# A change to a kernel

A Trainium2 kernel in raw Bass. Each change is traced through the code before it is run; then its result is given, and at the end why.

## The inputs

From the reference program:

~~~python
kernel_name = 'mk_xattn_ffn_d1_seqx_r4_2a9f97'
~~~

The reference program's inputs, by name, type and shape:

~~~text
x: float32 [4, 512, 512]
ctx_512: float32 [4, 512, 128]
L0_xattn_Wq: float32 [128, 128]
L0_xattn_Wk: float32 [128, 128]
L0_xattn_gamma_raw: float32 []
L0_ffn_router_w: float32 [8, 512]
L0_ffn_gate_w: float32 [8, 512, 352]
L0_ffn_up_w: float32 [8, 512, 352]
L0_ffn_down_w: float32 [8, 352, 512]
L0_ffn_s_gate_w: float32 [512, 704]
L0_ffn_s_gate_b: float32 [704]
L0_ffn_s_up_w: float32 [512, 704]
L0_ffn_s_up_b: float32 [704]
L0_ffn_s_down_w: float32 [704, 512]
L0_ffn_s_down_b: float32 [512]
~~~

## The kernel

This version passes the check below. Parts that the changes do not touch are left out, as marked.

~~~python
from contextlib import ExitStack
import concourse.bass as bass
from concourse import mybir
F32 = mybir.dt.float32
F16 = mybir.dt.float16
I32 = mybir.dt.int32
U32 = mybir.dt.uint32
ALU = mybir.AluOpType
ACT = mybir.ActivationFunctionType
AX = mybir.AxisListType
P = 128
NB, S, D = 4, 512, 512
TB = S // P
NT = NB * TB
T = NB * S
C = 128
KD = D // P
E, TOPK = 8, 2
I = 352
SI = 704
HEADS = 4
EPS = 1e-5
KTH = int(S * 0.3)
WIN = 8
MIDDLE = KTH - WIN / 2 - 0.5
PROBES = 4
MAX_ACT_TILES = 3
START_Z = 0.52
SLOPE = 185.0
UNIT = 2.0 ** -10
WIDE = 9.0e-4
HALF_BITS = 0x1FBD1DF5
XS, WS, HS = 16.0, 64.0, 4.0
XW = XS * WS
HW = HS * WS
DOWN_ROWS = [0, 128, I - P]
DOWN_ZERO = [0, 0, 2 * P - (I - P)]
SH_ROWS = [0, 128, 256, 384, 512, SI - P]
SH_TAIL = SI - 5 * P
SH_ZERO = [0, 0, 0, 0, 0, P - SH_TAIL]
DC, SC = len(DOWN_ROWS), len(SH_ROWS)
GU = 2 * I
GU_HI, GU_LO = 0, KD * GU
DN_HI, DN_LO = 2 * KD * GU, 2 * KD * GU + DC * D
EW = DN_LO + DC * D
SH = (E - 2) * EW
SG_HI, SG_LO = SH, SH + KD * 2 * SI
SD_HI, SD_LO = SH + 2 * KD * 2 * SI, SH + 2 * KD * 2 * SI + SC * D
BLOCKS = T * TOPK // P + E - 1
SURE = 33
HEAD_BLOCKS = 21
GROUP = 8
TABLE_AT = {3: (0, 8), 4: (8, 16), 5: (16, 2 * NT)}
PLACES = 4
AT_BANK = [2, 3, 0, 1]
CONTEXT_AT, PROJ_AT = 2, 3
DUMMY = T
BCOLS = BLOCKS + BLOCKS % 2
ROW = 2 * D + 4
# ... lines 60 to 66 left out
        rows = [SH_ROWS[q]] if q < SC - 1 else [SI - SH_TAIL, SI - SH_TAIL]
# ... lines 68 to 75 left out
UNITS = weight_units()
EARLY = 2 * KD
PER_EXPERT = KD + DC
RANKED = EARLY + SC
SECOND = RANKED + PER_EXPERT
LATE = RANKED + (E - 2) * PER_EXPERT
LAST = LATE + PER_EXPERT
def act_tiles(b):
    return MAX_ACT_TILES if b == 1 else 2
def counts_before(b):
    return PROBES * sum(act_tiles(i) for i in range(b))
SUMMED = 2
X_STEPS = 2 * TB + 1
PE_LOWS = range(KD, 2 * KD)
LOW_PARTS = 2 * len(PE_LOWS)
def lows_done(n):
    return n - len(PE_LOWS)
FIRST_AT = [0, 2, 2, 2, 1, 1]
FIRST_LOW = [0, 0, 2, 2, 0, 2]
SECOND_AT = [2, 2, 2, 0]
BLOCK_UNITS = 2
AHEAD = sum(FIRST_AT) - PER_EXPERT
assert sum(FIRST_LOW) + 1 == PER_EXPERT
assert AHEAD + sum(SECOND_AT) + BLOCK_UNITS * HEAD_BLOCKS == len(UNITS) - SECOND
assert all(AHEAD + sum(SECOND_AT) + BLOCK_UNITS * min(4 * r - 1, HEAD_BLOCKS) >= PER_EXPERT * r for r in range(1, E))
def place_of(n):
    return (n - RANKED) % PLACES
def stage_counts():
    at, out = [0] * PLACES, []
    for n, (src, *_) in enumerate(UNITS):
        if n < RANKED:
            out.append(16 * len(src))
        else:
            at[place_of(n)] += 16 * len(src)
            out.append(at[place_of(n)])
    return out
STAGED = stage_counts()
def build(nc, x, ctx_in, wq, wk, gamma, router, gate, up, down, s_gate, s_gate_b, s_up, s_up_b, s_down, s_down_b,
          out, xn_dram):
    es = ExitStack()
    def sb(name, shape, dt=F32):
        return es.enter_context(nc.sbuf_tensor(name, shape, dt))
    def sem(name):
        return es.enter_context(nc.semaphore(name))
    def staged(n):
        cols = UNITS[n][3]
        if n < RANKED:
            at = 3 * EW + 2 * SI * n
            return W[:, at:at + 2 * cols].bitcast(F32), d_early[n]
        place = place_of(n)
        if place < 2:
            return stage[:, place, 0:cols], d_stage[place]
        return simf[:, (place - 2) * SI:(place - 2) * SI + cols], d_stage[place]
    dram = {"gate": gate, "up": up, "down": down, "s_gate": s_gate, "s_up": s_up, "s_down": s_down}
    W = sb("W", [P, E * EW], F16)
# ... lines 131 to 179 left out
    zeros16 = ylast[:, 0, :].bitcast(F16)
# ... lines 181 to 197 left out
    def rv(at, n):
        return rt[:, at:at + n]
# ... lines 200 to 248 left out
    bank = [es.enter_context(nc.psum_tensor(f"bank{i}", [P, 512], F32)) for i in range(8)]
# ... lines 250 to 275 left out
    s_xsum = sem("s_xsum")
    s_sigA = sem("s_sigA")
    s_A = sem("s_A")
    s_AT = sem("s_AT")
# ... lines 280 to 296 left out
    s_yps = sem("s_yps")
    s_y = sem("s_y")
    s_ehi = sem("s_ehi")
    s_key = sem("s_key")
    s_order = sem("s_order")
    s_whi = sem("s_whi")
    s_wloD = sem("s_wloD")
    s_lowps = sem("s_lowps")
    s_wloA = sem("s_wloA")
    s_cnt = sem("s_cnt")
    s_probe = sem("s_probe")
    s_xnD = sem("s_xnD")
    s_nrm = sem("s_nrm")
    s_xhi = sem("s_xhi")
    s_x2hi = sem("s_x2hi")
    s_top2 = sem("s_top2")
    s_wt = sem("s_wt")
    s_sel = sem("s_sel")
    s_rank = sem("s_rank")
# ... lines 316 to 332 left out
    def normalised(b, t):
        if b == 0:
            return (s_xn, t + 1) if t < 2 else (s_xnD, t - 1)
        return s_xn, TB * b + t - 1
    block = es.enter_context(nc.Block())
    N_CONST = 12
# ... lines 339 to 343 left out
        def load(n):
            place, loaded = staged(n)
            at = 0
            if n == RANKED - 1:
                for half, (name, _, row, col, cols) in enumerate(UNITS[n][0]):
                    sp.dma_start(place[half * SH_TAIL:(half + 1) * SH_TAIL, 0:cols], dram[name][row:row + SH_TAIL, :]).then_inc(loaded, 16)
                return
            for name, _, row, col, cols in UNITS[n][0]:
                sp.dma_start(place[:, at:at + cols], dram[name][row:row + P, col:col + cols]).then_inc(loaded, 16)
                at += cols
        def load_x(b):
            if b > 1:
                sp.wait_ge(s_xnT, TB * (b - 1))
                for t in range(TB):
                    sp.wait_ge(d_xn[t], 16 * (b - 1))
            sp.dma_start(xs[b % 2][:, :, :], x[b].rearrange("(t p) d -> p t d", p=P)).then_inc(d_x[b % 2], 16)
# ... lines 360 to 373 left out
        def load_ranked(n, expert):
            last = n - PLACES
            if last >= RANKED:
                sp.wait_ge(s_wloD, lows_done(last + 1))
            place, loaded = staged(n)
            at = 0
            for name, _, row, _, cols in UNITS[n][0]:
                src = dram[name][bass.ds(expert, 1), row:row + P, :].rearrange("o p i -> p (o i)")
                sp.dma_start(place[:, at:at + cols], src).then_inc(loaded, 16)
                at += cols
        def load_context(b):
            sp.wait_ge(s_sim, TB * b)
            sp.dma_start(kT[:, :].rearrange("p (t c) -> p t c", t=TB), ctx_in[b].rearrange("(t p) c -> p t c", p=P)).then_inc(d_ctx, 16)
# ... lines 387 to 414 left out
    def _(pool):
        chain = [0]
        def link(ins):
            chain[0] += 1
            ins.then_inc(s_pool, 1)
            pool.wait_ge(s_pool, chain[0])
# ... lines 421 to 425 left out
        pool.tensor_copy(ident16[:, :], ident[:, :]).then_inc(s_const, 1)
        pool.iota(rank8[:, :], [[1, 8]], base=1, channel_multiplier=0, allow_small_or_imprecise_dtypes=True).then_inc(s_const, 1)
        pool.memset(pw[:, 1, :], -0.5)
        for b in range(2):
            dve_tiles = TB - act_tiles(b)
            pool.memset(target[:, b, 0:dve_tiles], MIDDLE)
            last = pool.memset(target[:, b, dve_tiles:TB], 2 * MIDDLE - S)
        last.then_inc(s_const, 1)
        pool.wait_ge(s_const, 4)
        pool.memset(tail_lo[0:P - SH_TAIL, :], 0.0)
        link(pool.memset(hS[0:P - SH_TAIL, 1, SC - 1, :], 0.0))
        link(pool.memset(hS[32:33, 1, SC - 1, :], 1.0))
        pool.memset(hS[0:1, 1, SC - 1, :], 1.0).then_inc(s_const, 1)
        def power(n):
            pool.wait_ge(s_var, n + 1)
            pool.tensor_tensor(rstd[:, :], pw[:, 0, :], pw[:, 1, :], ALU.pow).then_inc(s_rstd, 1)
        def add_shared(b, t, src):
            g = TB * b + t
            pool.wait_ge(s_y, g + 1)
            pool.wait_ge(d_x1, 16 * TB * (b + 1))
            pool.dma_start(out[g * P:(g + 1) * P, :], src, accum_op=ALU.add).then_inc(d_y[t], 16)
        def routing_constants():
            link(pool.memset(upper, 1.0))
            pool.memset(ones16, 1.0)
            pool.affine_select(out=upper, in_=upper, compare_op=ALU.is_gt, fill=0.0, base=0, pattern=[[1, P]],
                               channel_multiplier=-1).then_inc(s_const, 1)
            pool.wait_ge(s_A, NT)
            pool.iota(io8, [[1, E]], base=0, channel_multiplier=0, allow_small_or_imprecise_dtypes=True).then_inc(s_const, 1)
            pool.iota(k128, [[P, 16]], base=0, channel_multiplier=0, allow_small_or_imprecise_dtypes=True).then_inc(s_const, 1)
            pool.iota(iota, [[1, P]], base=0, channel_multiplier=0, allow_small_or_imprecise_dtypes=True).then_inc(s_const, 1)
            pool.iota(tokn.rearrange("p (g k) -> p g k", k=2), [[P, NT], [0, 2]], base=1, channel_multiplier=1, allow_small_or_imprecise_dtypes=True).then_inc(s_const, 1)
            pool.iota(dumf, [[0, 1]], base=DUMMY + 1, channel_multiplier=1, allow_small_or_imprecise_dtypes=True).then_inc(s_const, 1)
            pool.wait_ge(s_badr, NB)
            pool.wait_ge(s_const, N_CONST - 3)
            pool.tensor_copy(iota16, iota).then_inc(s_const, 1)
        for b in range(NB):
            power(2 * b)
            pool.wait_ge(s_bad, b + 1)
            pool.partition_all_reduce(bad[:, 1:2], bad[:, 0:1], P, bass.bass_isa.ReduceOp.max).then_inc(s_badr, 1)
            power(2 * b + 1)
            if b == NB - 1:
                routing_constants()
            if b:
                for t in range(TB):
                    add_shared(b - 1, t, ys[:, t, :])
        def gather(j, p):
            link2(pool.tensor_copy(gidx[:, p:p + 1], idx[:, bass.ds(j, 1)]), s_gi, j + 1)
            pool.indirect_dma_start(out=xrow[p][:, :], out_offset=None, in_=xn_dram,
                                    in_offset=bass.IndirectOffsetOnAxis(ap=gidx[:, p:p + 1], axis=0)).then_inc(d_xg[p], 16)
        def scatter(j, m, p):
            link2(pool.tensor_copy(sidx[:, p:p + 1], idx[:, bass.ds(j, 1)]), s_si, j + 1)
            if isinstance(j, int) and j == 0:
                for i in range(TB):
                    pool.wait_ge(d_y[i], 16 * NB)
            pool.wait_ge(s_y2, j + 1)
            if not (isinstance(j, int) and j == 0):
                pool.wait_ge(d_sc[1 - p], 16 * (m + 1) if p else 16 * m)
            pool.sem_inc(s_held, 1)
            pool.indirect_dma_start(out=out, out_offset=bass.IndirectOffsetOnAxis(ap=sidx[:, p:p + 1], axis=0),
                                    in_=y2[:, p, :], in_offset=None, compute_op=ALU.add).then_inc(d_sc[p], 16)
        def link2(ins, s, v):
            ins.then_inc(s, 1)
            pool.wait_ge(s, v)
            pool.sem_inc(s_held, 1)
# ... lines 490 to 499 left out
        gather(2, 0)
        def step(j, m, p, fetch=True, alone=False, ends=False):
            if fetch:
                pool.wait_ge(s_x2, j + 2)
                gather(j + 3, 1 - p)
            if isinstance(j, int) and j == 0:
                add_shared(NB - 1, TB - 1, ylasts[TB - 1])
            elif not alone:
                scatter(j - 1, m if p else m - 1, 1 - p)
        def close(j):
            scatter(j, j // 2, j % 2)
        def finish(j):
            for i in range(2):
                pool.wait_ge(d_sc[i], 16 * ((j + 2 - i) // 2))
                pool.wait_ge(d_xg[i], 16 * ((min(j + 3, BLOCKS - 1) + 2 - i) // 2))
        run_blocks(pool, used, step, close, finish)
    @block.scalar
    def _(act):
        loads = iter(range(EARLY, len(UNITS)))
        def split_hi(n):
            src, hi, lo, cols, zero = UNITS[n]
            if n == LATE:
                act.wait_ge(s_gu, NB * SC)
            if n == LAST:
                act.wait_ge(s_yps, NT)
            place, loaded = staged(n)
            act.wait_ge(loaded, STAGED[n])
            act.activation(W[:, hi:hi + cols], place, ACT.Copy, scale=WS).then_inc(s_whi, 1)
        def split_some(k):
            for _ in range(k):
                split_hi(next(loads))
        act.wait_ge(s_wT, 1)
        act.activation(wqk[:, :], bank[0][:, 0:C], ACT.Copy).then_inc(s_wTc, 1)
        def early_hi(n):
            src, hi, lo, cols, zero = UNITS[n]
            place, loaded = staged(n)
            act.wait_ge(loaded, STAGED[n])
            act.activation(W[:, hi:hi + cols], place, ACT.Copy, scale=WS).then_inc(s_ehi, 1)
        def round_low(f):
            act.wait_ge(s_lowps, f + 1)
            lo = UNITS[PE_LOWS[f // 2]][2] + (f % 2) * (SI // 2)
            act.activation(W[:, lo:lo + SI // 2], bank[4 + f % 4][:, 0:SI // 2], ACT.Copy, scale=WS).then_inc(s_wloA, 1)
        def small_inputs():
            act.wait_ge(s_wT, 2)
            act.activation(rwT[:, :, 0:E], bank[2][:, 0:KD * E].rearrange("p (c e) -> p c e", c=KD), ACT.Copy, scale=WS).then_inc(s_wTc, 1)
            act.wait_ge(d_in, 16 * (3 + 2 * SC))
            act.wait_ge(s_const, 5)
            act.activation(tail_lo[0:1, :], ysh[0:1, 1, :], ACT.Copy, scale=HW).then_inc(s_wTc, 1)
            act.activation(gam[:, 1:2], gam[:, 0:1], ACT.Sigmoid).then_inc(s_gam, 1)
        def context_T(b):
            act.wait_ge(s_cT, 2 * b + 1)
            act.activation(qT[:, :], bank[0][:, :], ACT.Copy).then_inc(s_cTc, 1)
        def proj(b):
            act.wait_ge(s_cT, 2 * b + 2)
            act.activation(kT[:, :], bank[1][:, :], ACT.Copy).then_inc(s_cTc, 1)
        def scores(b, t):
            g = TB * b + t
            act.wait_ge(s_sim, g + 1)
            if b:
                act.wait_ge(s_AT, TB * b)
                act.wait_ge(s_x1, TB * (b - 1) + t + 1)
            act.activation(sim[:, t, :], bank[t % 2][:, :], ACT.Copy, scale=UNIT).then_inc(s_simc, 1)
        def sig_scores(b, t):
            g = TB * b + t
            act.wait_ge(s_simc, g + 1)
            if b:
                act.wait_ge(s_A, g - TB + 1)
            act.activation(sigs[t], sim[:, t, :], ACT.Sigmoid, scale=1.0 / ((C / HEADS) ** 0.5 * HEADS * UNIT)).then_inc(s_sigA, 1)
        def sh_sig(b, q):
            n = SC * b + q
            act.wait_ge(s_gu, n + 1)
            if n >= 2:
                act.wait_ge(s_hlo, n - 1)
            src, dst = (slice(0, P), slice(0, P)) if q < SC - 1 else (slice(0, SH_TAIL), slice(P - SH_TAIL, P))
            act.activation(sgt[dst, q % 2, :], bank[4 + 2 * (q % 2)][src, :], ACT.Silu, bias=bias[src, 0, q:q + 1],
                           scale=1.0 / XW).then_inc(s_sg, 1)
        def sh_hi(b, q):
            n = SC * b + q
            act.wait_ge(s_t2, n + 1)
            if b and q == 0:
                act.wait_ge(s_yps, TB * b)
            rows = slice(SH_ZERO[q], P)
            if q == SC - 1:
                act.activation(hS[rows, 1, q, :], sgt[rows, q % 2, :], ACT.Copy, scale=HS / XW)
            act.activation(hS[rows, 0, q, :], sgt[rows, q % 2, :], ACT.Copy, scale=HS / XW).then_inc(s_hhi, 1)
        def normalise(b, t):
            if t == 0:
                act.wait_ge(s_nrm, b + 1)
                act.wait_ge(d_x1, 16 * TB * (b + 1))
            act.activation(xs[b % 2][:, t, :], xs[b % 2][:, t, :], ACT.Identity, bias=aff[:, 1, t:t + 1],
                           scale=rstd[:, t:t + 1]).then_inc(s_xn, 1)
        def x_hi(b, t):
            g = TB * b + t
            act.wait_ge(s_xnT, g + 1)
            if b and t == 0:
                act.wait_ge(s_gu, SC * b)
            act.activation(xT[:, 0, :, t * P:(t + 1) * P], bank[2 + t % 2][:, :].rearrange("p (c t) -> p c t", c=KD),
                           ACT.Copy).then_inc(s_xhi, 1)
        def count(b, it):
            act.wait_ge(s_probe, PROBES * b + it + 1)
            for t in range(TB - act_tiles(b), TB):
                act.activation(signs[:, t - (TB - act_tiles(b)), :], sim[:, t, :], ACT.Sign, bias=nprobe[:, t:t + 1],
                               accum_out=probe[:, 1, t:t + 1]).then_inc(s_cnt, 1)
        def apply_ln(b):
            act.wait_ge(s_aff, b + 1)
            for t in range(TB):
                act.activation(xs[b % 2][:, t, :], xs[b % 2][:, t, :], ACT.Identity, bias=aff[:, 1, t:t + 1],
                               scale=aff[:, 0, t:t + 1]).then_inc(s_xa, 1)
        def shared_out(b, t, dst):
            g = TB * b + t
            act.wait_ge(s_yps, g + 1)
            if 0 < b < NB - 1:
                act.wait_ge(d_y[t], 16 * b)
            act.activation(dst, bank[4 + t][:, :], ACT.Copy, scale=1.0 / HW).then_inc(s_y, 1)
        def x_total(b, t):
            act.wait_ge(d_x[b], 16)
            if b and t == 0:
                act.wait_ge(s_aff, 1)
            if b or t > 1:
                act.wait_ge(s_xsum, X_STEPS * b + max(t - 1, 0))
            act.activation(sgt[:, t % 2, :], xs[b][:, t, :], ACT.Copy, accum_out=x_sum[:, 0, t:t + 1]).then_inc(s_xsum, 1)
        def x_mean(b):
            act.wait_ge(s_xsum, X_STEPS * b + TB)
            act.activation(x_sum[:, 1, :], x_sum[:, 0, :], ACT.Copy, scale=-1.0 / D).then_inc(s_xsum, 1)
        def x_square(b, t):
            act.wait_ge(s_xsum, X_STEPS * b + TB + max(t, 1))
            act.activation(sgt[:, t % 2, :], xs[b][:, t, :], ACT.Square, bias=x_sum[:, 1, t:t + 1],
                           accum_out=x_sum[:, 2, t:t + 1]).then_inc(s_xsum, 1)
        context_T(0)
        early_hi(0)
# ... lines 630 to 641 left out
        def first_batch():
# ... lines 643 to 655 left out
            context_T(1)
            split_some(SC)
            apply_ln(0)
            proj(1)
            for f in range(4):
                round_low(f)
            for t in range(TB):
                x_total(1, t)
            x_mean(1)
            for t in range(TB):
                x_square(1, t)
            for f in range(4, LOW_PARTS):
                round_low(f)
        def second_batch():
            sh_sig(0, 0)
            count(1, 1)
            count(1, 2)
            sh_hi(0, 0)
            sh_sig(0, 1)
            count(1, 3)
            context_T(2)
            sh_hi(0, 1)
            sh_sig(0, 2)
            for t in range(TB):
                sig_scores(1, t)
            proj(2)
            sh_hi(0, 2)
            sh_sig(0, 3)
            apply_ln(1)
            for q in range(4, SC):
                sh_hi(0, q - 1)
                sh_sig(0, q)
            sh_hi(0, SC - 1)
# ... lines 689 to 710 left out
        for b in range(NB):
# ... lines 712 to 723 left out
            x_hi(b, 1)
            if b:
                shared_out(b - 1, 0, ys[:, 0, :])
                shared_out(b - 1, 1, ys[:, 1, :])
            if 0 < b < NB - 1:
                count(b + 1, 0)
            x_hi(b, 2)
            x_hi(b, 3)
            if b == 0:
                count(1, 0)
        shared_out(NB - 2, 2, ys[:, 2, :])
        shared_out(NB - 2, 3, ys[:, 3, :])
        act.wait_ge(s_xnT, NT)
        for q in range(SC):
            sh_sig(NB - 1, q)
            if q == 0:
                act.wait_ge(s_top2, 1)
                act.activation(wt[:, 0, :], wt[:, 1, :], ACT.Sigmoid, scale=1.0 / XW).then_inc(s_wt, 1)
                act.wait_ge(s_wt, 1)
                act.activation(wt[:, 1, :], wt[:, 1, :], ACT.Sigmoid, scale=-1.0 / XW).then_inc(s_wt, 1)
                act.wait_ge(s_wt, 2)
                for i in range(TB):
# ... lines 746 to 753 left out
        def routed_x(j, p):
            act.wait_ge(s_x2ps, j + 1)
            if not (isinstance(j, int) and j < 2):
                act.wait_ge(s_gu2, j - 1)
            act.activation(xT2[:, p, 0, :, :], bank[0][:, :].rearrange("p (c t) -> p c t", c=KD), ACT.Copy).then_inc(s_x2hi, 1)
        for t in range(TB):
            if t < TB - 1:
# ... lines 761 to 764 left out
        def routed_sig(j, p):
            act.wait_ge(s_gu2, j + 1)
            act.activation(sg2[:, p, :], bank[4 + 2 * p][:, 0:I], ACT.Silu, scale=1.0 / XW).then_inc(s_sig2, 1)
        def routed_h(j, p):
            act.wait_ge(s_h2ps, j + 1)
            if not (isinstance(j, int) and j < 2):
                act.wait_ge(s_y2ps, j - 1)
            act.activation(hT2[:, 0, :, p, :], bank[1][:, 0:DC * P].rearrange("p (c t) -> p c t", c=DC), ACT.Copy).then_inc(s_h2hi, 1)
        def routed_y(j, m, p):
            act.wait_ge(s_y2ps, j + 1)
            if isinstance(j, int) and j < 2:
                act.wait_ge(d_y[2 + p], 16 * NB)
            else:
                act.wait_ge(d_sc[p], 16 * m)
            act.activation(y2[:, p, :], bank[2 + p][:, :], ACT.Copy, scale=wcol[:, bass.ds(j, 1)]).then_inc(s_y2, 1)
        def step(j, m, p, fetch=True, alone=False, ends=False):
            first_block = isinstance(j, int) and j == 0
            if not first_block and not alone:
# ... lines 783 to 793 left out
        act.wait_ge(s_route, 1)
        def close(j):
            routed_h(j, j % 2)
            routed_y(j, j // 2, j % 2)
        def finish(j):
            pass
        run_blocks(act, used, step, close, finish)
    @block.tensor
    def _(pe):
        def keep_on(n):
            for _ in range(n):
                pe.matmul(bank[7][:, :], zeros16[:, 0:P], zeros16[:, 0:512], start=True, stop=True)
        def form_low(f):
            n = PE_LOWS[f // 2]
            at = (f % 2) * (SI // 2)
            pe.wait_ge(s_ehi, n + 1)
            pe.wait_ge(s_const, 2)
            if f >= 4:
                pe.wait_ge(s_wloA, f - 3)
            o = bank[4 + f % 4][:, 0:SI // 2]
            hi = UNITS[n][1] + at
            pe.matmul(o, ident[:, :], staged(n)[0][:, at:at + SI // 2], start=True, stop=False)
            pe.matmul(o, minus16[:, :], W[:, hi:hi + SI // 2], start=False, stop=True).then_inc(s_lowps, 1)
        pe.wait_ge(s_zero, 1)
        keep_on(4)
        pe.wait_ge(s_const, 1)
        pe.wait_ge(d_w, 32)
        pe.matmul(bank[0][:, 0:C], below[:, 0:C], below[:, C:2 * C], start=True, stop=True).then_inc(s_wT, 1)
        def transpose_router():
            pe.wait_ge(d_in, 16 * (3 + 2 * SC))
            for c in range(KD):
                last = pe.transpose(bank[2][:, c * E:(c + 1) * E], ysh[0:E, 0, c * P:(c + 1) * P], ident[0:E, 0:E])
            last.then_inc(s_wT, 1)
        def context_T(b):
            pe.wait_ge(d_ctx, 16 * (b + 1))
            if b == 0:
                pe.wait_ge(s_wTc, 1)
            else:
                pe.wait_ge(s_simc, TB * b)
                if b > 1:
                    pe.wait_ge(s_lgc, b - 1)
            for t in range(TB):
                last = pe.transpose(bank[0][:, t * P:(t + 1) * P], kT[:, t * C:(t + 1) * C], ident[:, :])
            last.then_inc(s_cT, 1)
        def proj(b):
            pe.wait_ge(s_cTc, 2 * b + 1)
            pe.matmul(bank[1][:, :], wqk[:, :], qT[:, :], start=True, stop=True).then_inc(s_cT, 1)
        def scores(b, t):
            g = TB * b + t
            if t == 0:
                pe.wait_ge(s_cTc, 2 * b + 2)
            if t < 2:
                if b:
                    pe.wait_ge(s_x1, TB * (b - 1) + t + 3)
            else:
                pe.wait_ge(s_simc, g - 1)
            pe.matmul(bank[t % 2][:, :], kT[:, t * P:(t + 1) * P], qT[:, :], start=True, stop=True).then_inc(s_sim, 1)
# ... lines 851 to 868 left out
        def masked_A(t):
            if t == 0:
                pe.wait_ge(s_rw, 1)
                pe.wait_ge(s_cTc, 4)
            pe.wait_ge(s_A, t + 1)
            pe.matmul(bank[AT_BANK[t]][:, :], ident[:, :], sim[:, t, :], start=True, stop=False)
        def transpose_xn(b, t):
            g = TB * b + t
            pe.wait_ge(*normalised(b, t))
            if t >= 2:
                pe.wait_ge(s_xT, g - 1)
            for c in range(KD):
                last = pe.transpose(bank[2 + t % 2][:, c * P:(c + 1) * P], xs[b % 2][:, t, c * P:(c + 1) * P], ident[:, :])
            last.then_inc(s_xnT, 1)
        def logits(b):
            pe.wait_ge(s_xT, TB * (b + 1))
            pe.wait_ge(s_simc, min(TB * (b + 2), NT))
            for t in range(TB):
                o = bank[0][:, 2 * t * E:2 * (t + 1) * E]
                for c in range(KD):
                    xh, xl = (xT[:, s, c, t * P:(t + 1) * P] for s in range(2))
                    pe.matmul(o, xh, rwT[:, c, :], start=(c == 0), stop=False)
                    last = pe.matmul(o, xl, rwT[:, c, :], start=False, stop=(c == KD - 1))
            last.then_inc(s_lg, 1)
        def shared_up(b, q):
            n = SC * b + q
            if n == 0:
                pe.wait_ge(s_wloD, KD)
                pe.wait_ge(s_wloA, LOW_PARTS)
            if q == 0:
# ... lines 899 to 912 left out
        def down_part(b, t, tiles, last=False):
            o = bank[4 + t][:, :]
            for q in tiles:
                pe.wait_ge(s_hlo, SC * b + q + 1)
                hh, hl = (hS[:, s, q, t * P:(t + 1) * P] for s in range(2))
                wh, wl = W[:, SD_HI + q * D:SD_HI + (q + 1) * D], W[:, SD_LO + q * D:SD_LO + (q + 1) * D]
                pe.matmul(o, hh, wh, start=(q == 0), stop=False)
                if q < SC - 1:
                    pe.matmul(o, hh, wl, start=False, stop=False)
                    done = pe.matmul(o, hl, wh, start=False, stop=False)
                else:
                    done = pe.matmul(o, hl, wl, start=False, stop=True)
            if last:
                done.then_inc(s_yps, 1)
        def shared_down(b, t):
            down_part(b, t, range(SC), True)
        def down_first(b, tiles):
            pe.wait_ge(s_t2, SC * b + SC - 1 + (2 in tiles))
            if b == 0:
                pe.wait_ge(s_wloD, lows_done(RANKED))
            for t in tiles:
                down_part(b, t, range(SC - 2))
        def shared_down_pair(b):
            pe.wait_ge(s_t2, SC * b + SC - 1)
            if b == 0:
                pe.wait_ge(s_wloD, lows_done(RANKED))
            for t in range(2):
                down_part(b, t, range(SC - 1))
            for t in range(2):
                down_part(b, t, [SC - 1], True)
        def rank():
            pe.wait_ge(s_sel, 1)
            pe.wait_ge(s_const, N_CONST)
            pe.matmul(bank[2][:, 0:NT * E], upper, selsum, start=True, stop=False)
            for g in range(NT - 1):
                k = NT - 1 - g
                pe.matmul(bank[2][:, (g + 1) * E:NT * E].rearrange("p (g e) -> p g e", g=k), ones16,
                          selsum[:, g * E:(g + 1) * E].rearrange("p (g e) -> p g e", g=1).to_broadcast([P, k, E]),
                          start=False, stop=(g == NT - 2))
            for g in range(NT):
                last = pe.matmul(bank[3][:, 0:E], ones16, selsum[:, g * E:(g + 1) * E], start=(g == 0), stop=(g == NT - 1))
            last.then_inc(s_rank, 1)
        def table(n0, n1):
            for n in range(n0, n1):
                if n % GROUP == 0:
                    pe.wait_ge(s_oneh, n // GROUP + 1)
                if n == 0:
                    pe.wait_ge(s_lgc, NB)
                pe.matmul(bank[n % 2][:, 0:BCOLS], oneh[:, n, :], valh[:, n, :],
                          start=(n < 2), stop=(n >= 2 * NT - 2)).then_inc(s_tabp, 1)
# ... lines 963 to 972 left out
        for b in range(NB):
            if b:
                for q in range(SC - 1):
                    shared_up(b - 1, q)
                    if b + 1 < NB and q == 1:
                        context_T(b + 1)
                    if b + 1 < NB and q == 2:
                        proj(b + 1)
            else:
                context_T(1)
                proj(1)
                for t in range(SUMMED):
                    masked_A(t)
            for t in range(TB):
                transpose_A(b, t)
            if b == 0:
                for f in range(4, LOW_PARTS):
                    form_low(f)
            if b:
                shared_up(b - 1, SC - 1)
                down_first(b - 1, (0, 1))
# ... lines 994 to 1016 left out
        def routed_x(j, m, p):
            pe.wait_ge(d_xg[p], 16 * (m + 1))
            if isinstance(j, int) and j == 0:
                pe.wait_ge(s_route, 1)
            else:
                pe.wait_ge(s_x2, j)
            for c in range(KD):
                last = pe.transpose(bank[0][:, c * P:(c + 1) * P], xrow[p][:, c * P:(c + 1) * P], ident[:, :])
            last.then_inc(s_x2ps, 1)
        def routed_up(j, p, at, between=None):
# ... lines 1027 to 1045 left out
        def routed_hT(j, p):
            pe.wait_ge(s_h2, j + 1)
            if not (isinstance(j, int) and j == 0):
                pe.wait_ge(s_h2lo, j)
            for c in range(DC):
                last = pe.transpose(bank[1][:, c * P:(c + 1) * P], h2[:, p, DOWN_ROWS[c]:DOWN_ROWS[c] + P], ident[:, :])
            last.then_inc(s_h2ps, 1)
# ... lines 1053 to 1064 left out
        def where(j):
            return pe.value_load(wbase[0:1, bass.ds(j, 1)], min_val=0, max_val=(E - 1) * EW)
# ... lines 1067 to 1088 left out
        def close(j):
            routed_hT(j, j % 2)
            routed_down(j, j % 2, where(j))
        def finish(j):
            pass
        run_blocks(pe, used, step, close, finish)
    @block.vector
    def _(dve):
        chain = [0]
        def link(ins):
            chain[0] += 1
            ins.then_inc(s_chain, 1)
            dve.wait_ge(s_chain, chain[0])
        dve.memset(ylast[:, :, :], 0.0).then_inc(s_zero, 1)
        def weight_lo(n):
            src, hi, lo, cols, zero = UNITS[n]
            if n < EARLY:
                dve.wait_ge(s_ehi, n + 1)
            else:
                dve.wait_ge(s_whi, n - EARLY + 1)
            rows = slice(P - SH_TAIL, P) if n == RANKED - 1 else slice(0, P)
            last = dve.scalar_tensor_tensor(W[rows, lo:lo + cols], staged(n)[0][rows], WS, W[rows, hi:hi + cols], ALU.mult, ALU.subtract)
            if zero and n >= RANKED:
                link(last)
                link(dve.memset(W[0:zero, hi:hi + cols], 0.0))
                last = dve.memset(W[0:zero, lo:lo + cols], 0.0)
            last.then_inc(s_wloD, 1)
        for n in range(KD - 1):
            weight_lo(n)
        dve.wait_ge(s_const, 4)
        def small_parts():
            dve.wait_ge(d_in, 16 * (3 + 2 * SC))
            dve.wait_ge(s_wTc, 3)
            dve.scalar_tensor_tensor(rwT[:, :, E:2 * E], bank[2][:, 0:KD * E].rearrange("p (c e) -> p c e", c=KD), WS,
                                     rwT[:, :, 0:E], ALU.mult, ALU.subtract)
            dve.scalar_tensor_tensor(tail_lo[32:33, :], ysh[0:1, 1, :], HW, tail_lo[0:1, :], ALU.mult, ALU.subtract).then_inc(s_rw, 1)
            dve.tensor_scalar(biasS[:, 1, :], bias[:, 1, :], XW, None, ALU.mult)
        def gamma_parts():
            dve.wait_ge(s_gam, 1)
            dve.tensor_scalar(gam[:, 2:3], gam[:, 1:2], -1.0, 1.0, ALU.mult, ALU.add)
            link(dve.tensor_scalar(gam[:, 3:4], gam[:, 1:2], 0.5, None, ALU.mult))
        def row_stats(src, tiles):
            for t in tiles:
                last = dve.bn_stats(stats[:, t, :], src[:, t, :])
            return last
        def x_variance(b):
            dve.wait_ge(s_xsum, X_STEPS * (b + 1))
            dve.tensor_scalar(pw[:, 0, :], x_sum[:, 2, :], 1.0 / D, EPS, ALU.mult, ALU.add).then_inc(s_var, 1)
        def variance():
            for t in range(TB):
                last = dve.bn_aggr(mv[:, t, :], stats[:, t, :])
            link(last)
            dve.tensor_scalar(pw[:, 0, :], mv[:, :, 1], EPS, None, ALU.add).then_inc(s_var, 1)
        def score_stats(b, tiles):
            for t in tiles:
                dve.wait_ge(s_simc, TB * b + t + 1)
                last = dve.bn_stats(sim_stats[:, t, :], sim[:, t, :])
                if b == 0 and t == 0:
                    weight_lo(3)
            return last
        def threshold_start(b):
            link(score_stats(b, range(TB) if b == 0 else range(2, TB)))
            for t in range(TB):
                last = dve.bn_aggr(sim_mv[:, t, :], sim_stats[:, t, :])
            link(last)
            if b > 1:
                dve.wait_ge(d_x[b % 2], 16 * (b // 2 + 1))
                row_stats(xs[b % 2], range(0, 2))
            link(dve.tensor_scalar(spread[:, 0, :], sim_mv[:, :, 1], 1e-36, None, ALU.max))
            half = spread[:, 1, :].bitcast(I32)
            link(dve.tensor_scalar(half, spread[:, 0, :].bitcast(I32), 1, None, ALU.logical_shift_right))
            link(dve.tensor_scalar(half, half, HALF_BITS, None, ALU.add))
            std = spread[:, 1, :]
            dve.scalar_tensor_tensor(probe[:, 0, :], std, START_Z, sim_mv[:, :, 0], ALU.mult, ALU.add)
            dve.scalar_tensor_tensor(lo_[:, 0, :], std, START_Z - 1, sim_mv[:, :, 0], ALU.mult, ALU.add)
            dve.scalar_tensor_tensor(hi_[:, 0, :], std, START_Z + 1, sim_mv[:, :, 0], ALU.mult, ALU.add)
            for end, count in ((lo_, MIDDLE + SLOPE), (hi_, MIDDLE - SLOPE)):
                dve.memset(end[:, 1, 0:TB - act_tiles(b)], count)
                last = dve.memset(end[:, 1, TB - act_tiles(b):TB], 2 * count - S)
            link(last)
            dve.tensor_scalar(nprobe[:, :], probe[:, 0, :], -1.0, None, ALU.mult).then_inc(s_probe, 1)
        def threshold_probe(b, it):
# ... lines 1171 to 1175 left out
                                         accum_out=probe[:, 1, t:t + 1])
            link(last)
            if b == 1 and it == 0:
                x_variance(1)
                copy_logits(0)
            if b == 1 and it == 1:
                shared_hidden(0, 0)
            if b == 1 and it == 2:
                layer_norm_x(1)
                weight_lo(12)
            if b == 1 and it == 3:
                shared_hidden(0, 1)
                weight_lo(13)
            if b > 1 and it == 0:
                link(row_stats(xs[b % 2], range(2, TB)))
                x_lo(b - 1, 2)
                x_lo(b - 1, 3)
                variance()
            if b > 1 and it == 1:
                copy_logits(b - 1)
                largest_logits(range(0 if b == 2 else TB * (b - 1), TB * b))
            if b > 1 and it == 2:
# ... lines 1198 to 1208 left out
            if it < PROBES - 1:
# ... lines 1210 to 1214 left out
                dve.tensor_tensor(nprobe[:, :], dif[:, 0, :], lo_[:, 0, :], ALU.subtract)
                dve.tensor_tensor(probe[:, 0, :], lo_[:, 0, :], dif[:, 0, :], ALU.subtract).then_inc(s_probe, 1)
                dve.wait_ge(s_probe, PROBES * b + it + 2)
        def threshold_end(b):
# ... lines 1219 to 1238 left out
            dve.tensor_scalar(msk[:, 0, :], hi_[:, 1, :], float(KTH - WIN), None, ALU.is_lt)
            dve.tensor_tensor(msk[:, 2, :], top[:, :, 0], hi_[:, 0, :], ALU.is_equal)
            dve.tensor_scalar(msk[:, 3, :], sim_mv[:, :, 1], WIDE, None, ALU.is_gt)
            link(dve.tensor_scalar(msk[:, 1, :], hi_[:, 1, :], float(KTH - 1), None, ALU.is_gt))
            dve.tensor_reduce(bad[:, 0:1], msk[:, :, :].rearrange("p k t -> p (k t)"), AX.X, ALU.max).then_inc(s_bad, 1)
            for t in range(TB):
                last = dve.scalar_tensor_tensor(pick[:, t, :], rank8[:, :], dif[:, 0, t:t + 1], top[:, t, :], ALU.is_equal, ALU.mult)
            link(last)
            link(dve.tensor_reduce(thr[:, :], pick[:, :, :], AX.X, ALU.add))
            if b == 0:
                weight_lo(8)
                weight_lo(9)
        def threshold_below(t):
            link(dve.scalar_tensor_tensor(below[:, :], sim[:, t, :], hi_[:, 0, t:t + 1], sim[:, t, :], ALU.is_gt, ALU.subtract,
                                          reverse1=True))
            link(dve.max(top[:, t, :], below[:, :]))
        def threshold_check(b):
            dve.wait_ge(s_badr, b + 1)
            link(dve.tensor_copy(badi[:, :], bad[:, 1:2]))
            if b:
                shared_hidden(b - 1, 3)
            else:
                weight_lo(10)
                small_parts()
            missed = dve.value_load(badi[0:1, 0:1], min_val=0, max_val=1)
            rounds = KTH // 8
            per_tile = 1 + 2 * rounds + 2
            with dve.If(missed > 0):
                for t in range(TB):
                    at = (TB * b + t) * per_tile
                    dve.tensor_copy(below[:, :], sim[:, t, :]).then_inc(s_fall, 1)
                    dve.wait_ge(s_fall, at + 1)
# ... lines 1271 to 1282 left out
        def layer_norm_x(b):
            dve.wait_ge(s_rstd, 2 * b + 1)
            link(dve.tensor_scalar(aff[:, 0, :], rstd[:, :], gam[:, 2:3], None, ALU.mult))
            if b > 1:
                link(dve.scalar_tensor_tensor(aff[:, 1, :], mv[:, :, 0], -1.0, aff[:, 0, :], ALU.mult, ALU.mult))
            else:
                link(dve.tensor_tensor(aff[:, 1, :], x_sum[:, 1, :], aff[:, 0, :], ALU.mult))
            dve.tensor_scalar(aff[:, 0, :], aff[:, 0, :], 1.0, None, ALU.add).then_inc(s_aff, 1)
        def mask(b):
            for t in range(TB):
                g = TB * b + t
                dve.wait_ge(s_sigA, g + 1)
                dve.scalar_tensor_tensor(sim[:, t, :], sim[:, t, :], thr[:, t:t + 1], sigs[t], ALU.is_ge,
                                         ALU.mult).then_inc(s_A, 1)
        def residual(b):
# ... lines 1298 to 1304 left out
            for t in range(TB):
                g = TB * b + t
                dve.wait_ge(s_AT, g + 1)
                dve.scalar_tensor_tensor(xs[b % 2][:, t, :], bank[AT_BANK[t]][:, :], gam[:, 3:4], xs[b % 2][:, t, :], ALU.mult,
                                         ALU.add).then_inc(s_x1, 1)
            dve.wait_ge(s_x1, TB * (b + 1))
        def normalise(b):
            link(row_stats(xs[b % 2], range(TB)))
            variance()
            if b:
                shared_lo(b - 1, SC - 1)
            else:
                weight_lo(11)
            if b + 1 < NB:
                score_stats(b + 1, range(0, 2))
            dve.wait_ge(s_rstd, 2 * b + 2)
            link(dve.tensor_scalar(rstd[:, :], rstd[:, :], XS, None, ALU.mult))
            dve.scalar_tensor_tensor(aff[:, 1, :], mv[:, :, 0], -1.0, rstd[:, :], ALU.mult, ALU.mult).then_inc(s_nrm, 1)
            if b == 0:
                dve.wait_ge(s_nrm, 1)
                dve.wait_ge(d_x1, 16 * TB)
                for t in range(2, TB):
                    dve.tensor_scalar(xs[0][:, t, :], xs[0][:, t, :], rstd[:, t:t + 1], aff[:, 1, t:t + 1], ALU.mult,
                                      ALU.add).then_inc(s_xnD, 1)
            if b in (0, NB - 1):
                for t in range(TB):
                    x_lo(b, t)
        def x_lo(b, t):
            dve.wait_ge(s_xhi, TB * b + t + 1)
            cols = slice(t * P, (t + 1) * P)
            dve.tensor_tensor(xT[:, 1, :, cols], bank[2 + t % 2][:, :].rearrange("p (c t) -> p c t", c=KD), xT[:, 0, :, cols],
                              ALU.subtract).then_inc(s_xT, 1)
        def copy_logits(b):
            dve.wait_ge(s_lg, b + 1)
            tiles = slice(TB * b, TB * (b + 1))
            halves = bank[0][:, 0:2 * TB * E].rearrange("p (t s e) -> p t s e", t=TB, s=2)
            link(dve.tensor_copy(lg[:, tiles, :], halves[:, :, 0, :]))
            dve.tensor_tensor(lg[:, tiles, :], halves[:, :, 1, :], lg[:, tiles, :], ALU.add).then_inc(s_lgc, 1)
            dve.wait_ge(s_lgc, b + 1)
        def largest_logits(tiles):
            for g in tiles:
                last = dve.max(mx[:, g, :], lg[:, g, :])
            link(last)
            for g in tiles:
                last = dve.max_index(mxi[:, g, :], mx[:, g, :], lg[:, g, :])
            link(last)
        def shared_lo(b, q):
            n = SC * b + q
            dve.wait_ge(s_hhi, n + 1)
            rows = slice(SH_ZERO[q], P)
            low = hS[:, 1, q, :] if q < SC - 1 else hS[0:SH_TAIL, 0, q, :]
            dve.scalar_tensor_tensor(low, sgt[rows, q % 2, :], HS / XW, hS[rows, 0, q, :], ALU.mult,
                                     ALU.subtract).then_inc(s_hlo, 1)
        def shared_hidden(b, q, last_lo=True):
            n = SC * b + q
            if q:
                shared_lo(b, q - 1)
            dve.wait_ge(s_sg, n + 1)
            rows = slice(SH_ZERO[q], P)
            ups = bank[5 + 2 * (q % 2)] if q < SC - 1 else bank[4 + 2 * (q % 2)]
            dve.scalar_tensor_tensor(sgt[rows, q % 2, :], ups[rows, :], biasS[rows, 1, q:q + 1], sgt[rows, q % 2, :],
                                     ALU.add, ALU.mult).then_inc(s_t2, 1)
            if q == SC - 1 and last_lo:
                shared_lo(b, q)
# ... lines 1369 to 1418 left out
        def later_weights(k):
            for _ in range(k):
                weight_lo(next(later))
        def one_hots(q):
            at = slice(GROUP * q, GROUP * (q + 1))
            def over(row, m):
                return row[:, at].rearrange("p (n o) -> p n o", o=1).to_broadcast([P, GROUP, m])
            def each(row, m):
                return row[:, 0:m].rearrange("p (o b) -> p o b", o=1).to_broadcast([P, GROUP, m])
            link(dve.tensor_tensor(eqh[:, at, :], each(iota16, BCOLS), over(hig16, BCOLS), ALU.is_equal))
            dve.tensor_tensor(oneh[:, at, :], each(iota16, P), over(low16, P), ALU.is_equal)
            dve.tensor_tensor(valh[:, at, :], eqh[:, at, :], over(tok16, BCOLS), ALU.mult).then_inc(s_oneh, 1)
# ... lines 1431 to 1439 left out
        def slots():
            dve.wait_ge(s_tabp, 2 * NT)
            dve.tensor_copy(tab[:, 0, :], bank[0][:, 0:BCOLS])
            link(dve.tensor_copy(tab[:, 1, :], bank[1][:, 0:BCOLS]))
            dve.tensor_scalar(choice[:, 1, :], tab[:, 1, 0:BLOCKS], 0.0, 1.0 / HW, ALU.is_gt, ALU.mult)
            link(dve.tensor_tensor(rown, tab[:, 0, 0:BLOCKS], tab[:, 1, 0:BLOCKS], ALU.add))
            dve.tensor_scalar(choice[:, 0, :], choice[:, 1, :], -1.0, 1.0 / HW, ALU.mult, ALU.add)
            link(dve.tensor_scalar(zer, rown, 0.0, dumf, ALU.is_equal, ALU.mult))
            dve.scalar_tensor_tensor(idx[:, :], rown, -1.0, zer, ALU.add, ALU.add).then_inc(s_route, 1)
# ... lines 1449 to 1459 left out
        def routed_x(j, p):
            weights = xrow[p][:, D:ROW // 2]
            dve.wait_ge(s_x2hi, j + 1)
            dve.tensor_tensor(second[:, p:p + 1], weights[:, 1:2], choice[:, 1, bass.ds(j, 1)], ALU.mult).then_inc(s_wsel, 1)
            dve.wait_ge(s_wsel, j + 1)
            dve.sem_inc(s_held, 1)
            dve.scalar_tensor_tensor(wcol[:, bass.ds(j, 1)], weights[:, 0:1], choice[:, 0, bass.ds(j, 1)], second[:, p:p + 1],
                                     ALU.mult, ALU.add)
            dve.tensor_tensor(xT2[:, p, 1, :, :], bank[0][:, :].rearrange("p (c t) -> p c t", c=KD), xT2[:, p, 0, :, :],
                              ALU.subtract).then_inc(s_x2, 1)
        def routed_hidden(j, p):
            dve.wait_ge(s_sig2, j + 1)
            if not (isinstance(j, int) and j < 2):
                dve.wait_ge(s_h2ps, j - 1)
            dve.scalar_tensor_tensor(h2[:, p, :], bank[5 + 2 * p][:, 0:I], HS / XW, sg2[:, p, :], ALU.mult,
                                     ALU.mult).then_inc(s_h2, 1)
        def routed_h(j, p):
            dve.wait_ge(s_h2hi, j + 1)
            dve.tensor_tensor(hT2[:, 1, :, p, :], bank[1][:, 0:DC * P].rearrange("p (c t) -> p c t", c=DC),
                              hT2[:, 0, :, p, :], ALU.subtract).then_inc(s_h2lo, 1)
        def step(j, m, p, fetch=True, alone=False, ends=False):
            first_block = isinstance(j, int) and j == 0
            if not first_block and not alone:
                routed_h(j - 1, 1 - p)
            if first_block or not (isinstance(j, int) and j == BLOCKS - 1):
                routed_x(j + 1, 1 - p)
            if isinstance(j, int) and 0 < j < HEAD_BLOCKS:
                later_weights(BLOCK_UNITS)
            routed_hidden(j, p)
            if first_block:
                later_weights(BLOCK_UNITS)
        routed_x(0, 0)
        later_weights(sum(SECOND_AT))
        def close(j):
            routed_h(j, j % 2)
        def finish(j):
            pass
        run_blocks(dve, used, step, close, finish)
    es.close()
def run_blocks(eng, used, step, close, finish):
    for j in range(HEAD_BLOCKS):
        step(j, j // 2, j % 2)
    with eng.Fori(0, (SURE - HEAD_BLOCKS) // 2) as i:
        step(2 * i + HEAD_BLOCKS, i + HEAD_BLOCKS // 2, 1)
        step(2 * i + (HEAD_BLOCKS + 1), i + (HEAD_BLOCKS // 2 + 1), 0)
    count = eng.value_load(used, min_val=0, max_val=BLOCKS)
    rest(eng, count, SURE, False, step, close, finish)
# ... lines 1507 to 1519 left out
def kernel(**inputs):
# ... lines 1521 to 1531 left out
    for name, shape in shapes.items():
        arrays[name + "_in"] = np.ascontiguousarray(inputs[name]).reshape(shape)
        args.append(nc.dram_tensor(name + "_in", shape, F32, kind="ExternalInput").ap())
    out = nc.dram_tensor("out_dram", (T + P, D), F32, kind="ExternalOutput").ap()
    xn_dram = nc.dram_tensor("xn_dram", (T + P, ROW // 2), F32, kind="Internal").ap()
# ... lines 1537 to 1540 left out
~~~

## The check

Each version is built for the chip and then run in the instruction-level simulator with its race detector on. The run must end, and the outputs must be finite and agree with the reference within bounds. A version can fail by a data race, a semaphore race, a deadlock, NaN or inf, wrong values, a read of memory that it has not written, or a refusal by the build. The simulator fills memory that was never written with NaN and refuses most reads of bytes that still belong to an earlier tile.

## Change 1, to the kernel above

~~~diff
--- before.py
+++ after.py
@@ -88,8 +88,9 @@
 X_STEPS = 2 * TB + 1
 PE_LOWS = range(KD, 2 * KD)
 LOW_PARTS = 2 * len(PE_LOWS)
+POOL_LOWS = range(2 * KD, 2 * KD + SC)
 def lows_done(n):
-    return n - len(PE_LOWS)
+    return n - len(PE_LOWS) - len(POOL_LOWS)
 FIRST_AT = [0, 2, 2, 2, 1, 1]
 FIRST_LOW = [0, 0, 2, 2, 0, 2]
 SECOND_AT = [2, 2, 2, 0]
@@ -303,6 +304,8 @@
     s_wloD = sem("s_wloD")
     s_lowps = sem("s_lowps")
     s_wloA = sem("s_wloA")
+    s_scaled = sem("s_scaled")
+    s_wloP = sem("s_wloP")
     s_cnt = sem("s_cnt")
     s_probe = sem("s_probe")
     s_xnD = sem("s_xnD")
@@ -436,6 +439,15 @@
         link(pool.memset(hS[0:P - SH_TAIL, 1, SC - 1, :], 0.0))
         link(pool.memset(hS[32:33, 1, SC - 1, :], 1.0))
         pool.memset(hS[0:1, 1, SC - 1, :], 1.0).then_inc(s_const, 1)
+        def scale_weight(n):
+            st, loaded = staged(n)
+            pool.wait_ge(loaded, STAGED[n])
+            pool.tensor_scalar(st, st, WS, 1.0, ALU.mult, ALU.mult).then_inc(s_scaled, 1)
+        def weight_lo(n):
+            src, hi, lo, cols, zero = UNITS[n]
+            pool.wait_ge(s_whi, n - EARLY + 1)
+            rows = slice(P - SH_TAIL, P) if n == RANKED - 1 else slice(0, P)
+            pool.tensor_tensor(W[rows, lo:lo + cols], staged(n)[0][rows], W[rows, hi:hi + cols], ALU.subtract).then_inc(s_wloP, 1)
         def power(n):
             pool.wait_ge(s_var, n + 1)
             pool.tensor_tensor(rstd[:, :], pw[:, 0, :], pw[:, 1, :], ALU.pow).then_inc(s_rstd, 1)
@@ -458,11 +470,22 @@
             pool.wait_ge(s_badr, NB)
             pool.wait_ge(s_const, N_CONST - 3)
             pool.tensor_copy(iota16, iota).then_inc(s_const, 1)
+        for n in POOL_LOWS:
+            scale_weight(n)
         for b in range(NB):
             power(2 * b)
             pool.wait_ge(s_bad, b + 1)
             pool.partition_all_reduce(bad[:, 1:2], bad[:, 0:1], P, bass.bass_isa.ReduceOp.max).then_inc(s_badr, 1)
+            if b == 0:
+                pool.wait_ge(s_AT, 1)
+                pool.wait_ge(s_scaled, len(POOL_LOWS))
+                for n in POOL_LOWS[:4]:
+                    weight_lo(n)
             power(2 * b + 1)
+            if b == 0:
+                pool.wait_ge(s_xnD, 2)
+                for n in POOL_LOWS[4:]:
+                    weight_lo(n)
             if b == NB - 1:
                 routing_constants()
             if b:
@@ -524,7 +547,9 @@
                 act.wait_ge(s_yps, NT)
             place, loaded = staged(n)
             act.wait_ge(loaded, STAGED[n])
-            act.activation(W[:, hi:hi + cols], place, ACT.Copy, scale=WS).then_inc(s_whi, 1)
+            if n in POOL_LOWS:
+                act.wait_ge(s_scaled, n - EARLY + 1)
+            act.activation(W[:, hi:hi + cols], place, ACT.Copy, scale=1.0 if n in POOL_LOWS else WS).then_inc(s_whi, 1)
         def split_some(k):
             for _ in range(k):
                 split_hi(next(loads))
@@ -929,13 +954,13 @@
         def down_first(b, tiles):
             pe.wait_ge(s_t2, SC * b + SC - 1 + (2 in tiles))
             if b == 0:
-                pe.wait_ge(s_wloD, lows_done(RANKED))
+                pe.wait_ge(s_wloP, len(POOL_LOWS))
             for t in tiles:
                 down_part(b, t, range(SC - 2))
         def shared_down_pair(b):
             pe.wait_ge(s_t2, SC * b + SC - 1)
             if b == 0:
-                pe.wait_ge(s_wloD, lows_done(RANKED))
+                pe.wait_ge(s_wloP, len(POOL_LOWS))
             for t in range(2):
                 down_part(b, t, range(SC - 1))
             for t in range(2):
@@ -1182,10 +1207,8 @@
                 shared_hidden(0, 0)
             if b == 1 and it == 2:
                 layer_norm_x(1)
-                weight_lo(12)
             if b == 1 and it == 3:
                 shared_hidden(0, 1)
-                weight_lo(13)
             if b > 1 and it == 0:
                 link(row_stats(xs[b % 2], range(2, TB)))
                 x_lo(b - 1, 2)
@@ -1245,9 +1268,6 @@
                 last = dve.scalar_tensor_tensor(pick[:, t, :], rank8[:, :], dif[:, 0, t:t + 1], top[:, t, :], ALU.is_equal, ALU.mult)
             link(last)
             link(dve.tensor_reduce(thr[:, :], pick[:, :, :], AX.X, ALU.add))
-            if b == 0:
-                weight_lo(8)
-                weight_lo(9)
         def threshold_below(t):
             link(dve.scalar_tensor_tensor(below[:, :], sim[:, t, :], hi_[:, 0, t:t + 1], sim[:, t, :], ALU.is_gt, ALU.subtract,
                                           reverse1=True))
@@ -1258,7 +1278,6 @@
             if b:
                 shared_hidden(b - 1, 3)
             else:
-                weight_lo(10)
                 small_parts()
             missed = dve.value_load(badi[0:1, 0:1], min_val=0, max_val=1)
             rounds = KTH // 8
@@ -1313,8 +1332,6 @@
             variance()
             if b:
                 shared_lo(b - 1, SC - 1)
-            else:
-                weight_lo(11)
             if b + 1 < NB:
                 score_stats(b + 1, range(0, 2))
             dve.wait_ge(s_rstd, 2 * b + 2)
~~~

### Trace

1. Hunks in order.
- Constants: `POOL_LOWS = range(8, 14)` (KD=4, SC=6); `lows_done(n)` becomes n−10. This touches the waits on s_wloD.
- New semaphores s_scaled and s_wloP.
- Pool `scale_weight`: in-place ×WS on the staged region of W, waits d_early[n], increments s_scaled. Pool `weight_lo`: writes `W[rows, lo:lo+cols]`, waits s_whi, increments s_wloP.
- Pool main: six scales before the batch loop; lows 8..11 after waits on s_AT≥1 and s_scaled≥6; lows 12, 13 after s_xnD≥2.
- ACT `split_hi`: for n in 8..13 waits s_scaled ≥ n−7 and uses scale 1.0.
- PE `down_first` and `shared_down_pair`: wait s_wloP≥6 in place of s_wloD.
- DVE: the calls `weight_lo(8..13)` are removed, with their s_whi waits and s_wloD increments.

2. Counts on s_wloD. EARLY=8, RANKED=14. DVE now increments for units 0..3 (value 4), then for 14, 15 and onward, so unit n brings the count to 4+(n−13)=n−9. `load_ranked` waits `lows_done(last + 1)` = last−9: last=14 gives 5, last=20 gives 11, and each equals the count after that unit's low. `shared_up` waits s_wloD≥KD=4, still met by units 0..3. Other uses of `lows_done` may sit in omitted lines, which are not assumed. The printed counts agree.

3. Staged bytes. For n<14, `at = 3*EW + 2*SI*n`, width 2·cols in F16, viewed as F32. EW = 2·4·704 + 2·3·512 = 8704, so 3·EW = 26112. Unit 8 starts at 37376. Unit 13 starts at 44416 and, with cols=512, ends at 45440, below SH = 52224. The hi and lo destinations SD_HI and SD_LO lie above SH, so the staged and destination ranges are disjoint. Both offsets are even, so the fp32 view is aligned.

4. Is every partition that `scale_weight(13)` reads written? `load` for n == RANKED−1 issues two DMAs into `place[half*64:(half+1)*64]`, with SH_TAIL = 704−640 = 64. Line 67 gives two source rows, so all 128 partitions are filled and STAGED = 32. `pool.wait_ge(loaded, STAGED[n])` is the same full count ACT waits for, so the read follows the landing.

5. Scale against ACT's read. Scale k (unit 8+k) raises s_scaled to k+1. ACT for n=8 waits 1, for n=11 waits 4, for n=13 waits 6. Only Pool increments it, one per instruction and in queue order. The Trainium skill (GPSIMD Engine Reference) says a Pool instruction completes when all eight cores have drained, and each core goes through instructions in turn, so value v means scale v has landed. ACT reads scaled data and applies 1.0. WS=64 is a power of two, so hi is bit-identical to before.

6. Pool reading its own scaled data. The same page warns that consecutive Pool instructions are no barrier between cores. `pool.wait_ge(s_scaled, len(POOL_LOWS))` precedes the first `weight_lo`, which closes the read-after-write on `st` for all six units. The read of hi is closed by `pool.wait_ge(s_whi, n - EARLY + 1)`: 1 for unit 8, 6 for unit 13, matching ACT's first six `split_hi` increments. The low is 64·w − hi in fp32, rounded to F16, the same value the DVE formed. The DVE's zero-fill branch needs `n >= RANKED` and never applied to these units.

7. Unit 13 rows 64..128. For q=5 the PE reads `wl` on all partitions. `tail_lo[0:P - SH_TAIL]` is memset by Pool, with rows 0 and 32 written by ACT and DVE; its definition is omitted. The new write covers partitions 64..127 only, which is disjoint from those. The PE's read of `tail_lo[32:33]` was formerly behind the DVE's `weight_lo(13)` increment, which followed `small_parts`. It is still ordered: `down_part` waits s_hlo, incremented by later DVE instructions, and `masked_A(0)` waits `s_rw` ≥1, attached to that very write, earlier on the PE queue. ACT's row-0 write is covered by DVE's `s_wTc` ≥3 wait before it.

8. Can the Pool's new waits form a cycle?
- The scales wait only on loads of early units. In `load` these carry no wait; the SP main sequence is omitted. Units 8..13 are loaded into unshared staging, each on its own d_early[n].
- ACT `split_some(SC)` in `first_batch` waits s_scaled, which depends on Pool's constant setup (s_const≥4, from earlier instructions) and on the loads. No ACT work after that point is needed.
- `s_AT`≥1 comes from `transpose_A(0, 0)`. It needs s_A (DVE `mask(0)`, after s_badr≥1, incremented just before the wait), `context_T(1)`, `proj(1)` and ACT copies. `apply_ln(0)` needs s_rstd≥1 from `power(0)`, already issued. None needs `power(1)`.
- s_whi 1..4 come before `apply_ln(0)` on ACT and are met.
- `s_xnD`≥2 needs s_rstd≥2 from `power(1)`, issued just before, and d_x1. DVE increments s_xnD twice (t=2,3), reaching exactly 2. `power(2)` is delayed, but `normalise(0)` does not need it.
- The PE wait s_wloP≥6 in `down_first(0)` occurs in loop pass b=1; Pool's lows depend only on work issued before that pass.
No cycle appears in the printed lines.

9. Reuse of the staged region. Offsets 37376..45440 fall in expert slots 4 (34816..43520) and 5 (43520..52224). Later `split_hi` on ACT and `weight_lo` on DVE overwrite them with expert weights. Previously the DVE's reads were ordered through s_wloD in `load_ranked`. Is the Pool's read now ordered before those writes? Slot 4 corresponds to units from 14+4·7 = 42. SECOND=21, AHEAD = 8−7 = 1, and sum(SECOND_AT)=6, so units through 27 (slots 0 and 1, below 17408) are split before the routed blocks, and unit 42 lies within the block steps. ACT has by then passed `act.wait_ge(s_yps, g + 1)` in `shared_out`, whose matmuls follow PE's `s_wloP` ≥6 wait. The DVE's writes follow ACT through s_whi. This mapping rests on the omitted `weight_units`, but it agrees with LATE and LAST using slots 6 and 7. The hazard is closed by that chain.

10. Legality. All Pool operands are in SBUF. `tensor_scalar` takes immediates with mult, mult, in place with identical patterns. `tensor_tensor` subtract has F32 and F16 inputs and an F16 output; the GPSIMD page states that the ordinary elementwise path computes in fp32. On mixed input dtypes for Pool the Trainium skill does not say, so a build refusal remains a residual risk with no printed line showing it. Both inputs start on the same partition (0 or 64).

11. Removed DVE waits. The s_whi waits ordered DVE after ACT's earlier `context_T(1)`. `small_parts` keeps its own waits on d_in and s_wTc≥3 for bank 2. The printed neighbours still have their links: `link(...thr...)` before `mask`, and `link(badi)` before `value_load`. In `normalise(0)`, `pw` is consumed through s_var, and `mv` is linked inside `variance`.

12. Weighing. No certain fault was found; counts, values and orderings hold. The riskiest new access is the Pool's read of the staged region against its later reuse by expert weights, closed by `pe.wait_ge(s_wloP, len(POOL_LOWS))` followed by ACT's s_yps waits. Next come the mixed-dtype Pool subtract (refusal) and orderings lost in omitted lines (race). The forecast is a pass.

Verdict before the run: it passes the check (chance of passing: 70 in 100).

### Result

The version failed with a data race.

~~~text
RaceCondition: Serialization hazard (Pool instruction with Q7 core 4 reading SBUF partitions 64-79 then Pool instruction with Q7 core 0 reading SBUF partitions 64-79): the earlier instruction is Pool instruction #35 and engine Pool is only synchronized with Pool instructions through #34 when the current instruction issues; two Q7 cores both reading, or both writing, the same 16 SBUF partitions at the same time can corrupt data and hang the Pool engine (seen on trn2 hardware). Make the Pool engine wait for the earlier instruction's completion before it issues the current one.
Earlier instruction:
I-640 :  PL TensorTensor wait:S[s_whi]>=5 out=[dt.float16@W_set+68608:[[69632, 128], [1, 512]]] in=[dt.float32@W_set+21504:[[34816, 128], [1, 512]], dt.float16@W_set+65536:[[69632, 128], [1, 512]]] op=AluOpType.subtract  update:S[s_wloP]++1
Current instruction:
I-642 :  PL TensorTensor wait:S[s_whi]>=6 out=[dt.float16@W_set+4525568:[[69632, 64], [1, 512]]] in=[dt.float32@W_set+2250432:[[34816, 64], [1, 512]], dt.float16@W_set+4522496:[[69632, 64], [1, 512]]] op=AluOpType.subtract  update:S[s_wloP]++1
~~~

## Trying a fix

The earlier line is I-640, low of unit 12, on partitions 0-127 after `s_whi` 5. The current line is I-642, low of unit 13, on 64 partitions after `s_whi` 6: its rows start at `P - SH_TAIL` = 64. Pool cores are counted from the operand's start partition, so partitions 64-79 belong to core 4 in the first and to core 0 in the second. The added `weight_lo` increments `s_wloP` but never waits on it, and `s_whi` comes from ACT. Pool needs completion of unit 12 before issuing unit 13. The same slip follows unit 13: `power(2)` starts at partition 0 again and waits only for `s_var`. A self-wait after every low covers both sides; a wait before unit 13 alone would leave the second open.

~~~diff
--- before.py
+++ after.py
@@ -449,4 +449,5 @@
             rows = slice(P - SH_TAIL, P) if n == RANKED - 1 else slice(0, P)
             pool.tensor_tensor(W[rows, lo:lo + cols], staged(n)[0][rows], W[rows, hi:hi + cols], ALU.subtract).then_inc(s_wloP, 1)
+            pool.wait_ge(s_wloP, n - EARLY + 1)
         def power(n):
             pool.wait_ge(s_var, n + 1)
~~~

Units 8 to 13 wait for 1 to 6, exactly their own increments, so no cycle is added, and PE's wait for 6 still holds. Unit 13 is fenced from unit 12 and from `power(2)`. The values and work stay as in the change. What remains is a second fault past this point, such as an ordering lost in left-out lines with the removed DVE waits. That risk is moderate; a pass is likelier. Chance of passing: 77 in 100.

The patched version passed the check.

The pass confirms that `s_wloP` waits in `weight_lo` clear the reported pair; the patched version was not run on a chip. The patch cures the fault, but the waits after units 8 to 11 add order that the core rule does not need, since their neighbours also start at partition 0, so Pool's own overlap there is given up. No run tested the wait after unit 13 alone, so its need before `power(2)` rests on reading.

## Why change 1 failed

The rule comes from the message: two Q7 cores must not both read, or both write, the same 16 partitions at once. Disjoint bytes do not lift it. The wait for `s_whi` 6 does not supply the completion of unit 12's low either, because ACT's increment in `split_hi` does not follow that low.

In the passing kernel the same slice ran on the DVE, which has no Q7 cores, so Pool had no instruction starting at partition 64 among these lows.

The message reports corruption and hangs on trn2. This kernel on a chip is not run.

The trace in hindsight. Step 7 visited the slice and closed on bytes alone: "The new write covers partitions 64..127 only, which is disjoint from those." Step 10 noted "Both inputs start on the same partition (0 or 64)" only as a legality point. Step 6 cited the warning that consecutive Pool instructions are no barrier between cores, but applied it only to the reads of `st` and hi.

No step set `weight_lo(13)` beside its Pool neighbour `weight_lo(12)`, or asked which Q7 core serves which partitions. Step 12's "counts, values and orderings hold" was therefore false on orderings, and the forecast of a pass fell with it.

The counts and offsets of steps 2, 3 and 5 recount correctly (staged 44416/2 = 22208 matches I-642, whose input offset is 64·34816 + 22208 = 2250432). The mixed-dtype refusal feared in steps 10 and 12 did not occur; the patched version keeps that subtract.

To carry over. When work moves to the Pool engine, compare the start partition of each operand with those of the Pool instructions before and after it. Where different start partitions give the same 16 partitions to two Q7 cores, and both read or both write there, check that the earlier instruction's completion is waited for, directly or through another engine, before the later one issues.
